# A change to a kernel

A Trainium2 kernel in raw Bass. Each change is traced through the code before it is run; then its result is given, and at the end why.

## The inputs

The reference program's inputs, by name, type and shape:

~~~text
L0_attn_x: float32 [16, 1024, 256]
L0_attn_W_ret: float32 [256, 256]
L0_attn_b_ret: float32 [256]
L0_attn_ln1_scale: float32 [256]
L0_attn_ln1_bias: float32 [256]
L0_attn_W1: float32 [256, 1024]
L0_attn_b1: float32 [1024]
L0_attn_W2: float32 [1024, 256]
L0_attn_b2: float32 [256]
L0_attn_ln2_scale: float32 [256]
L0_attn_ln2_bias: float32 [256]
L0_ffn_W_fc: float32 [1024, 256]
L0_ffn_ln_w: float32 [1024]
L0_ffn_ln_b: float32 [1024]
L0_ffn_W_proj: float32 [256, 1024]
~~~

## The kernel

This version passes the check below. Parts that the changes do not touch are left out, as marked.

~~~python
from contextlib import ExitStack
import concourse.bass as bass
from concourse import mybir
F32 = mybir.dt.float32
F16 = mybir.dt.float16
U32 = mybir.dt.uint32
ALU = mybir.AluOpType
ACT = mybir.ActivationFunctionType
AX_X = mybir.AxisListType.X
P = 128
H = 256
F = 1024
KC = H // P
FC = F // P
TILES = 4
TOK = TILES * P
HALF = 512
NG = 4
LAG = 2
LAG2 = 3
EARLY1 = 1
EARLY = 2
SQ = 3
NORM_SCALE = 2.0 ** 10
PART_SCALE = 2.0 ** 14
GATE_SCALE = 2.0 ** 6
EPS = 1e-5
class Step:
    def __init__(self, pair, offset):
        self.pair, self.offset = pair, offset
    def shift(self, n):
        return Step(self.pair, self.offset + n)
    @property
    def parity(self):
        return self.offset % 2
    def value(self, per, n):
        return self.pair * (2 * per) + (self.offset * per + n)
def preln_retention_ffn_ternary_kernel(nc, x, W_ret, b_ret, ln1_scale, ln1_bias, W1, b1, W2, b2,
                                       ln2_scale, ln2_bias, W_fc, ln_w, ln_b, W_proj, out):
    B, S, _ = x.shape
    BLOCKS = B * S // TOK
# ... lines 42 to 44 left out
    with ExitStack() as ctx:
        def sb(name, shape, dt=F32):
            return ctx.enter_context(nc.sbuf_tensor(name, shape, dt))
        def sem(name):
            return ctx.enter_context(nc.semaphore(name))
# ... lines 50 to 61 left out
        gate_col = sb("gate_col", [P, FC])
        ident, ones = sb("ident", [P, P]), sb("ones", [P, P])
        halves = sb("halves", [P, TOK])
        expo = sb("expo", [P, TILES])
        abs_sum = sb("abs_sum", [P, 2])
        thr, nthr = sb("thr", [P, 2]), sb("nthr", [P, 2])
# ... lines 68 to 70 left out
        w1_peak, w1_inv = sb("w1_peak", [P, KC]), sb("w1_inv", [P, KC])
        ret_scale, w1_scale, w2_scale, gate_back = (sb(n, [P, 1]) for n in
                                                    ("ret_scale", "w1_scale", "w2_scale", "gate_back"))
        x_in, x_bias = sb("x_in", [P, 2, TILES, H]), sb("x_bias", [P, 2, TILES, H])
        x0, hs, xhat = sb("x0", [P, TILES, H]), sb("hs", [P, TILES, H]), sb("xhat", [P, TILES, H])
        h_res = sb("h_res", [P, 2, TILES, H])
        z = sb("z", [P, TILES, H])
        x1, x2 = sb("x1", [P, 2, TILES, H]), sb("x2", [P, TILES, H])
        g2 = sb("g2", [P, FC, TOK])
        square = sb("square", [P, SQ, TOK])
        g_sum = sb("g_sum", [P, 2, TOK])
        y = sb("y", [P, 2, TILES, H])
        x0T_hi, x0T_lo = sb("x0T_hi", [P, KC, TOK], F16), sb("x0T_lo", [P, KC, TOK], F16)
        xhT_hi, xhT_lo = sb("xhT_hi", [P, KC, TOK], F16), sb("xhT_lo", [P, KC, TOK], F16)
# ... lines 85 to 88 left out
        def over(buffer, pattern, **sizes):
            return buffer[:].rearrange(pattern, **sizes)
        scratch = [g2[:, 4 * n:4 * n + 4].rearrange("p c n -> p (c n)") for n in range(2)]
        qproj_f = over(y, "p s t n -> p (s t) n")
        w2_raw = over(x1, "p s t n -> p (s t) n")
        lhs_bc = [buffer[:].bitcast(F32).rearrange("p c (e n) -> p (c e) n", n=P)[:, 0:FC] for buffer in (g2T_hi, g2T_lo)]
        LN = ("x", "h", "z", "1")
        bn = {n: sb(f"bn_{n}", [P, TILES, 6]) for n in LN}
        mv = {n: sb(f"mv_{n}", [P, TILES, 2]) for n in LN}
        neg_mean = {n: sb(f"neg_mean_{n}", [P, TILES]) for n in LN}
        var_eps = {n: sb(f"var_eps_{n}", [P, TILES]) for n in LN + ("g",)}
        rstd = {n: sb(f"rstd_{n}", [P, TILES]) for n in LN + ("g",)}
        g_back = sb("g_back", [P, TILES])
        neg_mean_g, mean_sq, mean2 = (sb(n, [P, TILES]) for n in ("neg_mean_g", "mean_sq", "mean2"))
        acc = [ctx.enter_context(nc.psum_tensor(f"acc{j}", [P, 2, H], F32)) for j in range(2)]
        ring = [ctx.enter_context(nc.psum_tensor(f"ring{j}", [P, HALF], F32)) for j in range(NG)]
        front = [ctx.enter_context(nc.psum_tensor(f"front{j}", [P, HALF], F32)) for j in range(2)]
        loaded = {n: sem(f"loaded_{n}") for n in ("W_ret", "W1", "W2", "W_fc_proj", "b_ret", "b1", "ln", "rows")}
        pool_setup, dve_setup, act_setup, pe_setup = (sem(n) for n in
                                                      ("pool_setup", "dve_setup", "act_setup", "pe_setup"))
        x_loaded, y_stored = [sem("x_loaded0"), sem("x_loaded1")], [sem("y_stored0"), sem("y_stored1")]
        bn_done = {n: sem(f"bn_done_{n}") for n in LN}
        mv_done = {n: sem(f"mv_done_{n}") for n in LN}
        st_ready = {n: sem(f"st_ready_{n}") for n in LN + ("g",)}
        rs_done = {n: sem(f"rs_done_{n}") for n in LN + ("g",)}
        x0_ready, xbias_ready = sem("x0_ready"), sem("xbias_ready")
        x0_transposed, x0_hi, x0_lo = sem("x0_transposed"), sem("x0_hi"), sem("x0_lo")
        gates_ready, tanh_ready, scan_ready = sem("gates_ready"), sem("tanh_ready"), sem("scan_ready")
        ret_back, hs_ready = sem("ret_back"), sem("hs_ready")
        xhat_ready, hmul_done, hres_ready = sem("xhat_ready"), sem("hmul_done"), sem("hres_ready")
# ... lines 119 to 121 left out
        zn_done, zmul_done, x1_ready = sem("zn_done"), sem("zmul_done"), sem("x1_ready")
        x2_ready, x1b_ready, gback_ready = sem("x2_ready"), sem("x1b_ready"), sem("gback_ready")
        x2_transposed, x2_hi, x2_lo = sem("x2_transposed"), sem("x2_hi"), sem("x2_lo")
        up2, gelu2 = sem("up2"), sem("gelu2")
        g2_hi, g2_lo, squared = sem("g2_hi"), sem("g2_lo"), sem("squared")
        g_added, sq_added = sem("g_added"), sem("sq_added")
        g_totals, g_means, g_diff = sem("g_totals"), sem("g_means"), sem("g_diff")
        down2, centred, y_ready = sem("down2"), sem("centred"), sem("y_ready")
        block = ctx.enter_context(nc.Block())
        def steps(engine, step, start, first):
            for k in range(start, first):
                step(Step(0, k))
            last = BLOCKS - 2
            with engine.Fori(0, (last - first) // 2) as pair:
                step(Step(pair, first), middle=True)
                step(Step(pair, first + 1), middle=True)
            for k in range(last, BLOCKS + 2):
                step(Step(0, k))
        def wait_alone(engine, past, past_value, semaphore, value):
            if not isinstance(value, int):
                engine.compute_val(value)
            engine.wait_ge(past, past_value)
            engine.wait_ge(semaphore, value)
        def at(k, middle, n):
            return not middle and k.offset == n
        def runs(k, middle, shift):
            return middle or 0 <= k.offset + shift < BLOCKS
        def add_chunk(engine, b, n, c, src, slots, done, added):
            engine.wait_ge(done, b.value(FC, c + 1))
            if c > 1:
                engine.wait_ge(added, b.value(FC - 1, c - 1))
            engine.tensor_tensor(g_sum[:, n], src[:, 0] if c == 1 else g_sum[:, n], src[:, c % slots], ALU.add)\
                .then_inc(added, 1)
        def half_pairs(b):
            return b.pair + b.offset // 2
        @block.sync
        def _(sp):
            def load(k):
                sp.dma_start(x_in[:, k.parity], x_flat[bass.ts(k.value(1, 0), TOK), :]
                             .rearrange("(t p) d -> p t d", p=P)).then_inc(x_loaded[k.parity], 16)
            load(Step(0, 0))
            for dst, src, name in ((wret_raw, W_ret, "W_ret"), (w1_raw, W1, "W1"), (w2_raw, W2, "W2")):
                sp.dma_start(dst[:], src.rearrange("(c p) d -> p c d", p=P)).then_inc(loaded[name], 16)
            load(Step(0, 1))
            for dst, src in ((wfc_raw, W_fc), (wproj_raw, W_proj)):
                sp.dma_start(dst[:], src.rearrange("(c p) d -> p c d", p=P)).then_inc(loaded["W_fc_proj"], 16)
            def step(k, middle=False):
                if runs(k, middle, 3) and runs(k, middle, 1):
                    sp.wait_ge(xbias_ready, k.shift(1).value(1, 1))
                    load(k.shift(3))
                if runs(k, middle, -2):
                    b = k.shift(-2)
                    sp.wait_ge(y_ready, b.value(1, 1))
                    sp.dma_start(out_flat[bass.ts(b.value(1, 0), TOK), :].rearrange("(t p) d -> p t d", p=P),
                                 y[:, b.parity]).then_inc(y_stored[b.parity], 16)
            for k in range(-1, 3):
                step(Step(0, k))
            with sp.Fori(0, (BLOCKS - 3 - 3) // 2) as pair:
                step(Step(pair, 3), middle=True)
                step(Step(pair, 4), middle=True)
            for k in range(BLOCKS - 3, BLOCKS + 2):
                step(Step(0, k))
            for s in y_stored:
                sp.wait_ge(s, 16 * BLOCKS // 2)
        @block.gpsimd
        def _(pool):
            pool.memset(ident[:], 0.0).then_inc(pool_setup, 1)
            pool.memset(ones[:], 1.0).then_inc(pool_setup, 1)
            pool.memset(halves[:], 0.5).then_inc(pool_setup, 1)
            pool.memset(expo[:], -0.5).then_inc(pool_setup, 1)
            pool.wait_ge(pool_setup, 4)
            pool.affine_select(out=ident[:], in_=ident[:], compare_op=ALU.not_equal, fill=1.0,
                               base=0, pattern=[[-1, P]], channel_multiplier=1).then_inc(pool_setup, 1)
            def over_partitions(n0, n1, count):
                pool.wait_ge(dve_setup, count)
                pool.partition_all_reduce(peak_all[:, n0:n1], peak[:, n0:n1], P, bass.bass_isa.ReduceOp.max)\
                    .then_inc(pool_setup, 1)
            def inverse_root(n, b):
                pool.wait_ge(st_ready[n], b.value(1, 1))
                pool.tensor_tensor(rstd[n][:], var_eps[n][:], expo[:], ALU.pow).then_inc(rs_done[n], 1)
                wait_alone(pool, pool_setup, 5, rs_done[n], b.value(1, 1))
            def normalise(dst, src, n, done):
                for t in range(TILES):
                    last = pool.tensor_scalar(dst[:, t], src[:, t], neg_mean[n][:, t:t + 1],
                                              rstd[n][:, t:t + 1], ALU.add, ALU.mult)
                last.then_inc(done, 1)
            def over_tiles(row):
                return row[:, None, :].to_broadcast([P, TILES, H])
            def step(k, middle=False):
                if runs(k, middle, -2):
                    b = k.shift(-2)
                    inverse_root("g", b)
                    pool.tensor_scalar(g_back[:], rstd["g"][:], gate_back[:, 0:1], None, ALU.mult)\
                        .then_inc(gback_ready, 1)
                if runs(k, middle, -1):
                    b = k.shift(-1)
                    inverse_root("1", b)
                    normalise(x2, x1[:, b.parity], "1", x2_ready)
                    pool.wait_ge(x2_ready, b.value(1, 1))
                    if not middle and b.offset == 0:
                        pool.wait_ge(dve_setup, SETUP_END)
                    pool.tensor_tensor(x1[:, b.parity], x1[:, b.parity], over_tiles(bp_row), ALU.add)\
                        .then_inc(x1b_ready, 1)
                if runs(k, middle, 1):
                    b = k.shift(1)
                    if at(k, middle, -1):
                        pool.wait_ge(x_loaded[0], 16)
                        pool.wait_ge(loaded["rows"], 16 * 5)
                    pool.tensor_tensor(x_bias[:, b.parity], x_in[:, b.parity], over_tiles(bias2_row), ALU.add)\
                        .then_inc(xbias_ready, 1)
                    inverse_root("h", b)
                    normalise(xhat, hs, "h", xhat_ready)
                if runs(k, middle, 2):
                    b = k.shift(2)
                    inverse_root("x", b)
                    normalise(x0, x_in[:, b.parity], "x", x0_ready)
                if at(k, middle, -1):
                    over_partitions(4, 5, B1_PEAK)
                    pool.wait_ge(dve_setup, ROWS)
                if runs(k, middle, 1):
                    b = k.shift(1)
                    pool.wait_ge(xhat_ready, b.value(1, 1))
                    pool.tensor_tensor(h_res[:, b.parity], xhat[:], over_tiles(s1_row), ALU.mult)\
                        .then_inc(hmul_done, 1)
                    pool.wait_ge(hmul_done, b.value(1, 1))
                    pool.tensor_tensor(h_res[:, b.parity], h_res[:, b.parity], over_tiles(hbias_row), ALU.add)\
                        .then_inc(hres_ready, 1)
                if runs(k, middle, -1):
                    for c in range(1, FC):
                        add_chunk(pool, k.shift(-1), 1, c, square, SQ, squared, sq_added)
                if runs(k, middle, 0):
                    inverse_root("z", k)
                    normalise(x1[:, k.parity], z, "z", zn_done)
                    pool.wait_ge(zn_done, k.value(1, 1))
                    pool.tensor_tensor(x1[:, k.parity], x1[:, k.parity], over_tiles(s2_row), ALU.mult)\
                        .then_inc(zmul_done, 1)
                    pool.wait_ge(zmul_done, k.value(1, 1))
                    pool.tensor_tensor(x1[:, k.parity], x1[:, k.parity], x_bias[:, k.parity], ALU.add)\
                        .then_inc(x1_ready, 1)
            over_partitions(0, 1, 1)
# ... lines 262 to 265 left out
        def _(act):
            cols = ((bret_col, b_ret, "b_ret"), (s1_col, ln1_scale, "b1"), (bias1_col, ln1_bias, "b1"),
                    (b1_col, b1, "b1"), (lnw_col, ln_w, "ln"), (lnb_col, ln_b, "ln"))
            rows = ((s1_row, ln1_scale), (hbias_row, ln1_bias), (b2_row, b2), (s2_row, ln2_scale),
                    (bias2_row, ln2_bias))
            for dst, src, name in cols:
                with nc.allow_non_contiguous_dma("a few hundred elements, once"):
                    act.dma_start(dst[:], src.rearrange("(c p) -> p c", p=P)).then_inc(loaded[name], 16)
            for dst, src in rows:
                act.dma_start(dst[:], src.partition_broadcast(P)).then_inc(loaded["rows"], 16)
            act.wait_ge(loaded["W_ret"], 16)
            act.wait_ge(dve_setup, RET_SCALES)
            act.activation(wret_hi[:], wret_raw[:], ACT.Copy, scale=part_inv[:, 0:1]).then_inc(act_setup, 1)
            def weights_high():
                act.wait_ge(dve_setup, W_SCALES)
                act.wait_ge(loaded["W1"], 16)
                for kc in range(KC):
                    act.activation(w1_hi[:, kc], w1_raw[:, kc], ACT.Copy, scale=w1_inv[:, kc:kc + 1])\
                        .then_inc(act_setup, 1)
                act.wait_ge(loaded["W2"], 16)
                act.activation(w2_hi[:], w2_raw, ACT.Copy, scale=part_inv[:, 2:3]).then_inc(act_setup, 1)
                act.wait_ge(loaded["W_fc_proj"], 16 * 2)
                for n, raw in enumerate((wfc_raw, wproj_raw)):
                    act.activation(scratch[n], raw[:].rearrange("p c d -> p (c d)"), ACT.Abs,
                                   accum_out=abs_sum[:, n:n + 1]).then_inc(act_setup, 1)
            def ternary_back(first, last):
                for n in range(first, last):
                    act.wait_ge(pe_setup, PE_SUMS + n + 1)
                    dst = (qfc[:, n // 2, (n % 2) * HALF:(n % 2 + 1) * HALF] if n < 4 else
                           qproj[:, 2 * (n - 4):2 * (n - 4) + 2].rearrange("p c d -> p (c d)"))
                    act.activation(dst, front[n % 2][:], ACT.Copy).then_inc(act_setup, 1)
            def high_parts(b, dst, transposed, done):
                for m in range(KC):
                    act.wait_ge(transposed, b.value(KC, m + 1))
                    act.activation(dst[:, m], front[m][:], ACT.Copy).then_inc(done, 1)
            def gelu_second(b, c):
                act.wait_ge(up2, b.value(FC, c + 1))
                act.activation(g2[:, c], ring[c % NG][:], ACT.Gelu, scale=1.0 / NORM_SCALE).then_inc(gelu2, 1)
            def gelu_and_high(k, c):
                g = ring[c % NG]
                act.wait_ge(up1, k.value(FC, c + 1))
                act.activation(g[:], g[:], ACT.Gelu_apprx_tanh, bias=b1_col[:, c:c + 1],
                               scale=w1_scale[:, 0:1]).then_inc(gelu1, 1)
                act.wait_ge(gelu1, k.value(FC, c + 1))
                act.activation(g1T_hi[:, c], g[:], ACT.Copy, scale=part_inv[:, 4:5]).then_inc(g1_hi, 1)
            def step(k, middle=False):
                if at(k, middle, 0):
                    act.wait_ge(dve_setup, ALL_SCALES)
                for c in range(FC):
                    if runs(k, middle, 0):
                        gelu_and_high(k, c)
                    if at(k, middle, 0) and c == 6:
                        ternary_back(0, 2)
                    if at(k, middle, 0) and c == 7:
                        ternary_back(2, 8)
                        act.wait_ge(act_setup, ACT_BANKS)
                        act.activation(qproj_f, qproj[:], ACT.Copy).then_inc(act_setup, 1)
                    if c == X0T_AT and runs(k, middle, 1):
                        high_parts(k.shift(1), x0T_hi, x0_transposed, x0_hi)
                    if c == GATES_AT and runs(k, middle, 1):
                        for m in range(KC):
                            act.wait_ge(gates_ready, k.shift(1).value(KC, m + 1))
                            act.activation(tanh[:, m], front[m][:], ACT.Tanh, bias=bret_col[:, m:m + 1],
                                           scale=ret_scale[:, 0:1]).then_inc(tanh_ready, 1)
                        if at(k, middle, -1):
                            weights_high()
                    if c == X2T_AT and runs(k, middle, -1):
                        high_parts(k.shift(-1), x2T_hi, x2_transposed, x2_hi)
                if runs(k, middle, -1):
                    gelu_second(k.shift(-1), 0)
                for c in range(FC):
                    if runs(k, middle, -1):
                        b = k.shift(-1)
                        if c + 1 < FC:
                            gelu_second(b, c + 1)
                        act.wait_ge(gelu2, b.value(FC, c + 1))
                        act.activation(g2T_hi[:, c], g2[:, c], ACT.Copy, scale=gate_col[:, c:c + 1])\
                            .then_inc(g2_hi, 1)
                        if c >= SQ:
                            act.wait_ge(sq_added, b.value(FC - 1, max(c - SQ, 1)))
                        act.activation(square[:, c % SQ], g2[:, c], ACT.Square).then_inc(squared, 1)
                    if c == XHAT_AT and runs(k, middle, 1):
                        high_parts(k.shift(1), xhT_hi, xh_transposed, xh_hi)
            steps(act, step, -1, 2)
        @block.vector
        def _(dve):
            count = [0]
            def link(instruction):
                count[0] += 1
                instruction.then_inc(dve_setup, 1)
                dve.wait_ge(dve_setup, count[0])
            def largest(n, src):
                link(dve.tensor_reduce(out=peak[:, n:n + 1], in_=src, axis=AX_X, op=ALU.max,
                                       apply_absolute_value=True))
            def powers(n0, n1):
                link(dve.tensor_scalar(peak_all[:, n0:n1], peak_all[:, n0:n1], 2.0 ** -60, None, ALU.max))
                link(dve.tensor_single_scalar(pow2[:, n0:n1].bitcast(U32), peak_all[:, n0:n1].bitcast(U32),
                                              0x7F800000, ALU.bitwise_and))
                link(dve.reciprocal(ipow2[:, n0:n1], pow2[:, n0:n1]))
                link(dve.tensor_scalar(part_inv[:, n0:n1], ipow2[:, n0:n1], PART_SCALE, None, ALU.mult))
# ... lines 366 to 408 left out
            def bias_scales():
                dve.wait_ge(pe_setup, PE_BIAS)
                link(dve.tensor_tensor(b1_col[:], ring[1][:, 0:FC], b1_col[:], ALU.add))
                largest(4, b1_col[:])
                assert count[0] == B1_PEAK
                dve.wait_ge(pool_setup, 8)
                link(dve.scalar_tensor_tensor(peak_all[:, 4:5], peak_all[:, 1:2], float(H), peak_all[:, 4:5],
                                              ALU.mult, ALU.add))
                powers(4, 5)
                link(dve.tensor_scalar(w2_scale[:], pow2[:, 2:3], pow2[:, 4:5], None, ALU.mult))
                link(dve.tensor_scalar(w2_scale[:], w2_scale[:], PART_SCALE ** -2, None, ALU.mult))
                assert count[0] == ALL_SCALES
            def thresholds():
                dve.wait_ge(pe_setup, PE_SUMS)
                link(dve.tensor_scalar(thr[:], ring[3][:, 0:2], 0.5 / (H * F), 0.5e-6, ALU.mult, ALU.add))
                link(dve.tensor_scalar(nthr[:], thr[:], -1.0, None, ALU.mult))
                assert count[0] == THRESHOLDS
            def below(n):
                flat = (wfc_raw, wproj_raw)[n][:].rearrange("p c d -> p (c d)")
                link(dve.tensor_scalar(scratch[n], flat, nthr[:, n:n + 1], None, ALU.is_lt))
            def above(n):
                flat = (wfc_raw, wproj_raw)[n][:].rearrange("p c d -> p (c d)")
                link(dve.scalar_tensor_tensor(flat, flat, thr[:, n:n + 1], scratch[n], ALU.is_gt, ALU.subtract))
                assert count[0] == (TERNARY_FC, TERNARY_PROJ)[n]
            def broadcast(n):
                for c in range(FC):
                    link(dve.tensor_scalar(lhs_bc[n][:, c], ones[:], (gate_col, lnb_col)[n][:, c:c + 1],
                                           None, ALU.mult))
            setup_parts = {(-1, X0T_AT): [ffn_scales], (-1, RET_AT): [weights_low],
                           (0, 0): [thresholds, lambda: below(0)], (0, 1): [lambda: above(0)],
                           (0, 2): [lambda: below(1)], (0, 4): [lambda: above(1)],
                           (0, 6): [lambda: broadcast(0)], (0, 7): [lambda: broadcast(1)]}
            def statistics(n, b, src, var_scale, eps):
                for t in range(TILES):
                    last = dve.bn_stats(bn[n][:, t], src[:, t])
                last.then_inc(bn_done[n], 1)
                wait_alone(dve, dve_setup, 1, bn_done[n], b.value(1, 1))
                for t in range(TILES):
                    last = dve.bn_aggr(mv[n][:, t], bn[n][:, t])
                last.then_inc(mv_done[n], 1)
                dve.wait_ge(mv_done[n], b.value(1, 1))
                dve.tensor_scalar(neg_mean[n][:], mv[n][:, :, 0], -1.0, None, ALU.mult)
                dve.tensor_scalar(var_eps[n][:], mv[n][:, :, 1], var_scale, eps, ALU.mult, ALU.add)\
                    .then_inc(st_ready[n], 1)
            def statistics_x(b):
                dve.wait_ge(x_loaded[b.parity], half_pairs(b) * 16 + 16)
                statistics("x", b, x_in[:, b.parity], NORM_SCALE ** -2, EPS * NORM_SCALE ** -2)
            def low_parts(b, dst_hi, dst_lo, hi_done, lo_done):
                for m in range(KC):
                    dve.wait_ge(hi_done, b.value(KC, m + 1))
                    dve.tensor_tensor(dst_lo[:, m], front[m][:], dst_hi[:, m], ALU.subtract).then_inc(lo_done, 1)
            def finish(b, middle):
                dve.wait_ge(g_totals, b.value(2, 1))
                dve.tensor_scalar(neg_mean_g[:], front[0][:, 0:TILES], -1.0 / F, None, ALU.mult).then_inc(g_means, 1)
                dve.wait_ge(g_means, b.value(3, 1))
                if middle or b.offset >= 2:
                    dve.wait_ge(y_stored[b.parity], half_pairs(b) * 16)
                dve.wait_ge(down2, b.value(1, 1))
                for t in range(TILES):
                    last = dve.scalar_tensor_tensor(y[:, b.parity, t], cs_row[:], neg_mean_g[:, t:t + 1],
                                                    acc[t // 2][:, t % 2], ALU.mult, ALU.add)
                last.then_inc(centred, 1)
            def variance_g(b):
                dve.wait_ge(g_totals, b.value(2, 2))
                dve.tensor_scalar(mean_sq[:], front[1][:, 0:TILES], 1.0 / F, EPS, ALU.mult, ALU.add)\
                    .then_inc(g_means, 1)
                dve.tensor_tensor(mean2[:], neg_mean_g[:], neg_mean_g[:], ALU.mult).then_inc(g_means, 1)
                dve.wait_ge(g_means, b.value(3, 3))
                dve.tensor_tensor(mean2[:], mean_sq[:], mean2[:], ALU.subtract).then_inc(g_diff, 1)
                dve.wait_ge(g_diff, b.value(1, 1))
                dve.tensor_scalar(var_eps["g"][:], mean2[:], EPS, None, ALU.max).then_inc(st_ready["g"], 1)
            def finish_out(b):
                dve.wait_ge(gback_ready, b.value(1, 1))
                dve.wait_ge(x1b_ready, b.value(1, 1))
                dve.wait_ge(centred, b.value(1, 1))
                for t in range(TILES):
                    last = dve.scalar_tensor_tensor(y[:, b.parity, t], y[:, b.parity, t], g_back[:, t:t + 1],
                                                    x1[:, b.parity, t], ALU.mult, ALU.add)
                last.then_inc(y_ready, 1)
            def step(k, middle=False):
                if runs(k, middle, -2):
                    finish(k.shift(-2), middle)
                    variance_g(k.shift(-2))
                for c in range(FC):
                    if runs(k, middle, 0):
                        dve.wait_ge(g1_hi, k.value(FC, c + 1))
                        dve.scalar_tensor_tensor(g1T_lo[:, c], ring[c % NG][:], part_inv[:, 4:5], g1T_hi[:, c],
                                                 ALU.mult, ALU.subtract).then_inc(g1_lo, 1)
                    if c == FINISH_AT and runs(k, middle, -2):
                        finish_out(k.shift(-2))
                    if c == X0T_AT and runs(k, middle, 1):
                        low_parts(k.shift(1), x0T_hi, x0T_lo, x0_hi, x0_lo)
                    if c == GATES_AT and runs(k, middle, 1):
                        b = k.shift(1)
                        for m in range(KC):
                            dve.wait_ge(tanh_ready, b.value(KC, m + 1))
                            first = b.parity == 0
                            dve.tensor_tensor_scan(ret[:, b.parity, m], halves[:], tanh[:, m],
                                                   -2.0 if first else ret[:, 0, m, TOK - 1:TOK],
                                                   ALU.mult, ALU.add).then_inc(scan_ready, 1)
                    if c == STAT1_AT and runs(k, middle, -1):
                        b = k.shift(-1)
                        dve.wait_ge(x1_ready, b.value(1, 1))
                        statistics("1", b, x1[:, b.parity], NORM_SCALE ** -2, EPS * NORM_SCALE ** -2)
                    if c == RET_AT and runs(k, middle, 1):
                        b = k.shift(1)
                        for j in range(2):
                            dve.wait_ge(ret_back, b.value(2, j + 1))
                            dve.scalar_tensor_tensor(hs[:, 2 * j:2 * j + 2].rearrange("p t d -> p (t d)"),
                                                     front[j][:], NORM_SCALE / 4,
                                                     x0[:, 2 * j:2 * j + 2].rearrange("p t d -> p (t d)"),
                                                     ALU.mult, ALU.add).then_inc(hs_ready, 1)
                        dve.wait_ge(hs_ready, b.value(2, 2))
                        statistics("h", b, hs, NORM_SCALE ** -2, EPS)
                    if c == X2T_AT and runs(k, middle, -1):
                        low_parts(k.shift(-1), x2T_hi, x2T_lo, x2_hi, x2_lo)
                    if c == STATX_AT and runs(k, middle, 2):
                        statistics_x(k.shift(2))
                    if not middle:
# ... lines 528 to 534 left out
                if runs(k, middle, 0):
                    dve.wait_ge(down1, k.value(1, 1))
                    dve.wait_ge(hres_ready, k.value(1, 1))
                    for j in range(2):
                        dve.scalar_tensor_tensor(z[:, 2 * j:2 * j + 2], acc[j][:], w2_scale[:, 0:1],
                                                 h_res[:, k.parity, 2 * j:2 * j + 2], ALU.mult, ALU.add)\
                            .then_inc(z_ready, 1)
                for c in range(FC):
                    if runs(k, middle, -1):
# ... lines 544 to 547 left out
                        dve.scalar_tensor_tensor(g2T_lo[:, c], g2[:, c], gate_col[:, c:c + 1],
                                                 g2T_hi[:, c], ALU.mult, ALU.subtract).then_inc(g2_lo, 1)
                    if c == XHAT_AT and runs(k, middle, 1):
                        low_parts(k.shift(1), xhT_hi, xhT_lo, xh_hi, xh_lo)
                    if c == STATZ_AT and runs(k, middle, 0):
                        dve.wait_ge(z_ready, k.value(2, 2))
                        statistics("z", k, z, 1.0, EPS)
                if at(k, middle, -1):
                    bias_scales()
            dve.wait_ge(loaded["W_ret"], 16)
            largest(0, wret_raw[:].rearrange("p c n -> p (c n)"))
            statistics_x(Step(0, 0))
            retention_weights()
            steps(dve, step, -1, 4)
        @block.tensor
        def _(pe):
            def transposes(src, done, totals_of=None):
                for m in range(KC):
                    if totals_of:
                        pe.wait_ge(g_means, totals_of.value(3, m + 1))
                    for t in range(TILES):
                        last = pe.transpose(front[m][:, t * P:(t + 1) * P], src[:, t, m * P:(m + 1) * P], ident[:])
                    last.then_inc(done, 1)
            def bias_products(c0, c1):
                pe.wait_ge(loaded["W1"], 16)
                pe.wait_ge(loaded["b1"], 16 * 3)
                for c in range(c0, c1):
                    for kc in range(KC):
                        last = pe.matmul(ring[1][:, c:c + 1], w1_raw[:, kc, c * P:(c + 1) * P],
                                         bias1_col[:, kc:kc + 1], start=(kc == 0), stop=(kc == KC - 1))
                if c1 == FC:
                    last.then_inc(pe_setup, 1)
            def ternary_transposes(n):
                if n == 0:
# ... lines 582 to 586 left out
                for i in range(4):
                    if n < 4:
                        kc, c = n // 2, 4 * (n % 2) + i
                        src = wfc_raw[:, c, kc * P:(kc + 1) * P]
                    else:
                        c, kc = 2 * (n - 4) + i // KC, i % KC
                        src = wproj_raw[:, kc, c * P:(c + 1) * P]
                    last = pe.transpose(front[n % 2][:, i * P:(i + 1) * P], src, ident[:])
                last.then_inc(pe_setup, 1)
            def ternary_rows():
                pe.wait_ge(act_setup, ACT_BANKS + 1)
                pe.wait_ge(dve_setup, BROADCASTS)
                pe.wait_ge(z_ready, 2)
                for n in range(2):
                    for c in range(FC):
                        last = pe.matmul(acc[n][:, 0], lhs_bc[n][:, c], qproj_f[:, c],
                                         start=(c == 0), stop=(c == FC - 1))
                last.then_inc(pe_setup, 1)
                pe.wait_ge(dve_setup, SETUP_END)
            def products(dst, parts, first=True, last=True, **kw):
                for n, (lhsT, rhs) in enumerate(parts):
                    mm = pe.matmul(dst, lhsT, rhs, start=first and n == 0, stop=last and n == len(parts) - 1, **kw)
                return mm
            def up_first(k, c):
                cols = slice(c * P, (c + 1) * P)
                products(ring[c % NG][:], [
                    p for kc in range(KC) for p in ((w1_hi[:, kc, cols], xhT_hi[:, kc]),
                                                    (w1_hi[:, kc, cols], xhT_lo[:, kc]),
                                                    (w1_lo[:, kc, cols], xhT_hi[:, kc]))]).then_inc(up1, 1)
            def down_first(k, c):
                pe.wait_ge(g1_lo, k.value(FC, c + 1))
                for t in range(TILES):
                    cols = slice(t * P, (t + 1) * P)
                    mm = products(acc[t // 2][:, t % 2], ((g1T_hi[:, c, cols], w2_hi[:, c]),
                                                          (g1T_hi[:, c, cols], w2_lo[:, c]),
                                                          (g1T_lo[:, c, cols], w2_hi[:, c])),
                                  first=c == 0 and t % 2 == 0, last=c == FC - 1, skip_group_check=True)
                if c == FC - 1:
                    mm.then_inc(down1, 1)
            def up_second(b, c):
                if c >= NG:
                    pe.wait_ge(gelu2, b.value(FC, c - NG + 1))
                products(ring[c % NG][:], [
                    (qfc[:, kc, c * P:(c + 1) * P], part[:, kc])
                    for kc in range(KC) for part in (x2T_hi, x2T_lo)]).then_inc(up2, 1)
            def totals(b, n):
                pe.wait_ge((g_added, sq_added)[n], b.value(FC - 1, FC - 1))
                for t in range(TILES):
                    last = pe.matmul(front[n][:, t:t + 1], g_sum[:, n, t * P:(t + 1) * P],
                                     ones[:, 0:1], start=t == 0, stop=True, skip_group_check=True)
                last.then_inc(g_totals, 1)
            def down_second(b, c):
                pe.wait_ge(g2_lo, b.value(FC, c + 1))
                for t in range(TILES):
                    cols = slice(t * P, (t + 1) * P)
                    mm = products(acc[t // 2][:, t % 2], ((g2T_hi[:, c, cols], qproj[:, c]),
                                                          (g2T_lo[:, c, cols], qproj[:, c])),
                                  first=c == 0 and t % 2 == 0, last=c == FC - 1, skip_group_check=True)
                if c == FC - 1:
                    mm.then_inc(down2, 1)
            def starts_early(k, middle):
                return middle or k.offset > 1
            def step(k, middle=False):
# ... lines 650 to 653 left out
                for c in range(FC + LAG):
                    if at(k, middle, 0) and c in (1, 3):
                        pe.wait_ge(dve_setup, B1_PEAK if c == 1 else THRESHOLDS)
                    if c < FC and runs(k, middle, 0) and not (c < EARLY1 and starts_early(k, middle)):
                        up_first(k, c)
                    if c >= LAG and runs(k, middle, 0):
                        if c == LAG and (middle or k.offset >= 2):
                            pe.wait_ge(centred, k.shift(-2).value(1, 1))
                        if at(k, middle, 0) and c == LAG:
                            pe.wait_ge(dve_setup, W2_PARTS)
                        if at(k, middle, 1) and c == LAG:
                            ternary_rows()
                        down_first(k, c - LAG)
                    if c in TOTALS_AT and runs(k, middle, -2):
                        totals(k.shift(-2), TOTALS_AT.index(c))
                    if c == X0T_AT and runs(k, middle, 1):
                        pe.wait_ge(x0_ready, k.shift(1).value(1, 1))
                        transposes(x0, x0_transposed, k.shift(-2) if runs(k, middle, -2) else None)
                    if c == GATES_AT and runs(k, middle, 1):
                        if at(k, middle, -1):
                            pe.wait_ge(dve_setup, RET_PARTS)
                        pe.wait_ge(x0_lo, k.shift(1).value(KC, KC))
                        for m in range(KC):
                            cols = slice(m * P, (m + 1) * P)
                            products(front[m][:], [
                                p for kc in range(KC) for p in ((wret_hi[:, kc, cols], x0T_hi[:, kc]),
                                                                (wret_hi[:, kc, cols], x0T_lo[:, kc]),
                                                                (wret_lo[:, kc, cols], x0T_hi[:, kc]))])\
                                .then_inc(gates_ready, 1)
                        if at(k, middle, -1):
                            bias_products(0, FC // 2)
                    if c == RET_AT and runs(k, middle, 1):
                        b = k.shift(1)
                        pe.wait_ge(scan_ready, b.value(KC, KC))
                        for t in range(TILES):
                            for m in range(KC):
                                mm = pe.transpose(front[t // 2][:, (t % 2) * H + m * P:(t % 2) * H + (m + 1) * P],
                                                  ret[:, b.parity, m, t * P:(t + 1) * P], ident[:])
                            if t % 2:
                                mm.then_inc(ret_back, 1)
                        if at(k, middle, -1):
                            bias_products(FC // 2, FC)
                    if c == X2T_AT and runs(k, middle, -1):
                        if runs(k, middle, 1):
                            pe.wait_ge(hs_ready, k.shift(1).value(2, 2))
                        pe.wait_ge(x2_ready, k.shift(-1).value(1, 1))
                        transposes(x2, x2_transposed)
                    if at(k, middle, 0) and c >= FC - 2:
                        ternary_transposes(2 * (c - FC + 2))
                        ternary_transposes(2 * (c - FC + 2) + 1)
                    ahead = c - (FC + LAG - 1 - EARLY)
                    if 0 <= ahead < EARLY and runs(k, middle, -1):
                        if ahead == 0:
                            pe.wait_ge(x2_lo, k.shift(-1).value(KC, KC))
                        up_second(k.shift(-1), ahead)
                for c in range(EARLY, FC + LAG2):
                    if runs(k, middle, -1):
                        if c < FC:
                            up_second(k.shift(-1), c)
                        if c >= LAG2:
# ... lines 714 to 720 left out
                            down_second(k.shift(-1), c - LAG2)
                    if c == XHAT_AT and runs(k, middle, 1):
                        if at(k, middle, 0):
                            pe.wait_ge(act_setup, ACT_BANKS)
                        pe.wait_ge(xhat_ready, k.shift(1).value(1, 1))
                        transposes(xhat, xh_transposed)
                        if at(k, middle, -1):
                            pe.wait_ge(act_setup, ACT_SUMS)
                            pe.matmul(ring[3][:, 0:2], ones[:], abs_sum[:], start=True, stop=True)\
                                .then_inc(pe_setup, 1)
            pe.wait_ge(pool_setup, 5)
            steps(pe, step, -1, 2)
X0T_AT, GATES_AT, STAT1_AT, RET_AT, X2T_AT = 1, 3, 2, 5, 6
TOTALS_AT = (0, 1)
FINISH_AT, STATX_AT = 3, 4
XHAT_AT, STATZ_AT = 2, 7
RET_SCALES = 7
RET_PARTS = RET_SCALES + 1
W_PEAKS = RET_PARTS + 2 + 3
W_SCALES = W_PEAKS + 4 + 4
W1_PARTS = W_SCALES + KC
W2_PARTS = W1_PARTS + 1
ROWS = W2_PARTS + 2
B1_PEAK = ROWS + 2
ALL_SCALES = B1_PEAK + 1 + 4 + 2
THRESHOLDS = ALL_SCALES + 2
TERNARY_FC = THRESHOLDS + 2
TERNARY_PROJ = TERNARY_FC + 2
BROADCASTS = TERNARY_PROJ + 2 * FC
SETUP_END = BROADCASTS + 2
ACT_SUMS = 1 + KC + 1 + 2
ACT_BANKS = ACT_SUMS + 8
PE_BIAS = 1
PE_SUMS = 2
PE_ROWS = PE_SUMS + 8 + 1
_INS = ["L0_attn_x", "L0_attn_W_ret", "L0_attn_b_ret", "L0_attn_ln1_scale", "L0_attn_ln1_bias", "L0_attn_W1",
        "L0_attn_b1", "L0_attn_W2", "L0_attn_b2", "L0_attn_ln2_scale", "L0_attn_ln2_bias", "L0_ffn_W_fc",
        "L0_ffn_ln_w", "L0_ffn_ln_b", "L0_ffn_W_proj"]
_OUTS = [((16, 1024, 256), "float32")]
def kernel(**inputs):
# ... lines 761 to 766 left out
    for name in _INS:
        a = _np.ascontiguousarray(inputs[name])
        arrays[f"in_{name}_dram"] = a
        args.append(nc.dram_tensor(f"in_{name}_dram", a.shape, _mybir.dt.from_np(a.dtype), kind="ExternalInput").ap())
    for i, (shape, dtype) in enumerate(_OUTS):
        dt = _mybir.dt.from_np(_np.dtype(dtype))
        args.append(nc.dram_tensor(f"out_{i}_dram", shape, dt, kind="ExternalOutput").ap())
# ... lines 774 to 778 left out
~~~

## The check

Each version is built for the chip and then run in the instruction-level simulator with its race detector on. The run must end, and the outputs must be finite and agree with the reference within bounds. A version can fail by a data race, a semaphore race, a deadlock, NaN or inf, wrong values, a read of memory that it has not written, or a refusal by the build. The simulator fills memory that was never written with NaN and refuses most reads of bytes that still belong to an earlier tile.

## Change 1, to the kernel above

~~~diff
--- before.py
+++ after.py
@@ -99,6 +99,7 @@
         var_eps = {n: sb(f"var_eps_{n}", [P, TILES]) for n in LN + ("g",)}
         rstd = {n: sb(f"rstd_{n}", [P, TILES]) for n in LN + ("g",)}
         g_back = sb("g_back", [P, TILES])
+        g_total = sb("g_total", [P, 2, TILES])
         neg_mean_g, mean_sq, mean2 = (sb(n, [P, TILES]) for n in ("neg_mean_g", "mean_sq", "mean2"))
         acc = [ctx.enter_context(nc.psum_tensor(f"acc{j}", [P, 2, H], F32)) for j in range(2)]
         ring = [ctx.enter_context(nc.psum_tensor(f"ring{j}", [P, HALF], F32)) for j in range(NG)]
@@ -208,11 +209,6 @@
             def over_tiles(row):
                 return row[:, None, :].to_broadcast([P, TILES, H])
             def step(k, middle=False):
-                if runs(k, middle, -2):
-                    b = k.shift(-2)
-                    inverse_root("g", b)
-                    pool.tensor_scalar(g_back[:], rstd["g"][:], gate_back[:, 0:1], None, ALU.mult)\
-                        .then_inc(gback_ready, 1)
                 if runs(k, middle, -1):
                     b = k.shift(-1)
                     inverse_root("1", b)
@@ -229,6 +225,13 @@
                         pool.wait_ge(loaded["rows"], 16 * 5)
                     pool.tensor_tensor(x_bias[:, b.parity], x_in[:, b.parity], over_tiles(bias2_row), ALU.add)\
                         .then_inc(xbias_ready, 1)
+                if runs(k, middle, -2):
+                    b = k.shift(-2)
+                    inverse_root("g", b)
+                    pool.tensor_scalar(g_back[:], rstd["g"][:], gate_back[:, 0:1], None, ALU.mult)\
+                        .then_inc(gback_ready, 1)
+                if runs(k, middle, 1):
+                    b = k.shift(1)
                     inverse_root("h", b)
                     normalise(xhat, hs, "h", xhat_ready)
                 if runs(k, middle, 2):
@@ -457,10 +460,15 @@
                 for m in range(KC):
                     dve.wait_ge(hi_done, b.value(KC, m + 1))
                     dve.tensor_tensor(dst_lo[:, m], front[m][:], dst_hi[:, m], ALU.subtract).then_inc(lo_done, 1)
+            def row_sums(b, n):
+                dve.wait_ge(g_totals, b.value(2, n + 1))
+                dve.tensor_reduce(out=g_total[:, n], in_=front[n][:].rearrange("p (t n) -> p t n", n=P),
+                                  axis=AX_X, op=ALU.add).then_inc(g_means, 1)
             def finish(b, middle):
-                dve.wait_ge(g_totals, b.value(2, 1))
-                dve.tensor_scalar(neg_mean_g[:], front[0][:, 0:TILES], -1.0 / F, None, ALU.mult).then_inc(g_means, 1)
-                dve.wait_ge(g_means, b.value(3, 1))
+                row_sums(b, 0)
+                dve.wait_ge(g_means, b.value(5, 1))
+                dve.tensor_scalar(neg_mean_g[:], g_total[:, 0], -1.0 / F, None, ALU.mult).then_inc(g_means, 1)
+                dve.wait_ge(g_means, b.value(5, 2))
                 if middle or b.offset >= 2:
                     dve.wait_ge(y_stored[b.parity], half_pairs(b) * 16)
                 dve.wait_ge(down2, b.value(1, 1))
@@ -469,11 +477,11 @@
                                                     acc[t // 2][:, t % 2], ALU.mult, ALU.add)
                 last.then_inc(centred, 1)
             def variance_g(b):
-                dve.wait_ge(g_totals, b.value(2, 2))
-                dve.tensor_scalar(mean_sq[:], front[1][:, 0:TILES], 1.0 / F, EPS, ALU.mult, ALU.add)\
-                    .then_inc(g_means, 1)
+                row_sums(b, 1)
                 dve.tensor_tensor(mean2[:], neg_mean_g[:], neg_mean_g[:], ALU.mult).then_inc(g_means, 1)
-                dve.wait_ge(g_means, b.value(3, 3))
+                dve.wait_ge(g_means, b.value(5, 4))
+                dve.tensor_scalar(mean_sq[:], g_total[:, 1], 1.0 / F, EPS, ALU.mult, ALU.add).then_inc(g_means, 1)
+                dve.wait_ge(g_means, b.value(5, 5))
                 dve.tensor_tensor(mean2[:], mean_sq[:], mean2[:], ALU.subtract).then_inc(g_diff, 1)
                 dve.wait_ge(g_diff, b.value(1, 1))
                 dve.tensor_scalar(var_eps["g"][:], mean2[:], EPS, None, ALU.max).then_inc(st_ready["g"], 1)
@@ -488,12 +496,13 @@
             def step(k, middle=False):
                 if runs(k, middle, -2):
                     finish(k.shift(-2), middle)
-                    variance_g(k.shift(-2))
                 for c in range(FC):
                     if runs(k, middle, 0):
                         dve.wait_ge(g1_hi, k.value(FC, c + 1))
                         dve.scalar_tensor_tensor(g1T_lo[:, c], ring[c % NG][:], part_inv[:, 4:5], g1T_hi[:, c],
                                                  ALU.mult, ALU.subtract).then_inc(g1_lo, 1)
+                    if c == VARIANCE_AT and runs(k, middle, -2):
+                        variance_g(k.shift(-2))
                     if c == FINISH_AT and runs(k, middle, -2):
                         finish_out(k.shift(-2))
                     if c == X0T_AT and runs(k, middle, 1):
@@ -561,10 +570,8 @@
             steps(dve, step, -1, 4)
         @block.tensor
         def _(pe):
-            def transposes(src, done, totals_of=None):
+            def transposes(src, done):
                 for m in range(KC):
-                    if totals_of:
-                        pe.wait_ge(g_means, totals_of.value(3, m + 1))
                     for t in range(TILES):
                         last = pe.transpose(front[m][:, t * P:(t + 1) * P], src[:, t, m * P:(m + 1) * P], ident[:])
                     last.then_inc(done, 1)
@@ -632,8 +639,7 @@
             def totals(b, n):
                 pe.wait_ge((g_added, sq_added)[n], b.value(FC - 1, FC - 1))
                 for t in range(TILES):
-                    last = pe.matmul(front[n][:, t:t + 1], g_sum[:, n, t * P:(t + 1) * P],
-                                     ones[:, 0:1], start=t == 0, stop=True, skip_group_check=True)
+                    last = pe.transpose(front[n][:, t * P:(t + 1) * P], g_sum[:, n, t * P:(t + 1) * P], ident[:])
                 last.then_inc(g_totals, 1)
             def down_second(b, c):
                 pe.wait_ge(g2_lo, b.value(FC, c + 1))
@@ -664,11 +670,17 @@
                         if at(k, middle, 1) and c == LAG:
                             ternary_rows()
                         down_first(k, c - LAG)
-                    if c in TOTALS_AT and runs(k, middle, -2):
-                        totals(k.shift(-2), TOTALS_AT.index(c))
+                    if c == 0 and runs(k, middle, -2):
+                        totals(k.shift(-2), 0)
+                    if c == VARIANCE_AT and runs(k, middle, -2):
+                        if runs(k, middle, 1):
+                            pe.wait_ge(tanh_ready, k.shift(1).value(KC, KC))
+                        totals(k.shift(-2), 1)
                     if c == X0T_AT and runs(k, middle, 1):
+                        if runs(k, middle, -2):
+                            pe.wait_ge(g_means, k.shift(-2).value(5, 1))
                         pe.wait_ge(x0_ready, k.shift(1).value(1, 1))
-                        transposes(x0, x0_transposed, k.shift(-2) if runs(k, middle, -2) else None)
+                        transposes(x0, x0_transposed)
                     if c == GATES_AT and runs(k, middle, 1):
                         if at(k, middle, -1):
                             pe.wait_ge(dve_setup, RET_PARTS)
@@ -684,6 +696,8 @@
                             bias_products(0, FC // 2)
                     if c == RET_AT and runs(k, middle, 1):
                         b = k.shift(1)
+                        if runs(k, middle, -2):
+                            pe.wait_ge(g_means, k.shift(-2).value(5, 4))
                         pe.wait_ge(scan_ready, b.value(KC, KC))
                         for t in range(TILES):
                             for m in range(KC):
@@ -730,10 +744,9 @@
                                 .then_inc(pe_setup, 1)
             pe.wait_ge(pool_setup, 5)
             steps(pe, step, -1, 2)
-X0T_AT, GATES_AT, STAT1_AT, RET_AT, X2T_AT = 1, 3, 2, 5, 6
-TOTALS_AT = (0, 1)
-FINISH_AT, STATX_AT = 3, 4
-XHAT_AT, STATZ_AT = 2, 7
+X0T_AT, GATES_AT, STAT1_AT, RET_AT, X2T_AT = 1,3,2,5,6
+VARIANCE_AT, FINISH_AT, STATX_AT = 4,7,7
+XHAT_AT, STATZ_AT = 2,7
 RET_SCALES = 7
 RET_PARTS = RET_SCALES + 1
 W_PEAKS = RET_PARTS + 2 + 3
~~~

### Trace

1. The hunks in order.
   - `g_total` [P, 2, TILES] is added in SBUF, 32 bytes per partition.
   - Pool: the `"g"` inverse root and `g_back` move from the head of the step to after `x_bias`, before `"h"`.
   - DVE: `row_sums(b, n)` reduces `front[n]` into `g_total[:, n]`. `finish` and `variance_g` read `g_total`, and `g_means` goes from 3 to 5 increments per block.
   - DVE: `variance_g` moves from before the c loop to c == 4.
   - PE: `transposes` loses its `g_means` waits.
   - PE: `totals` uses four transposes that fill all of `front[n]`.
   - PE: `totals(.,1)` moves from c == 1 to c == 4, behind `tanh_ready` if `runs(k, middle, 1)`.
   - PE: X0T waits `g_means` 5,1 and RET waits 5,4, both under the same kind of guard.
   - Constants: FINISH_AT goes 3 to 7, STATX_AT 4 to 7, and VARIANCE_AT = 4 is new.

2. Arithmetic and legality. `g_sum[:, n]` holds features on partitions and tokens on the free axis. Four 128x128 fp32 transposes put tokens on partitions, 128 partial sums per t. `"p (t n) -> p t n"` reduced over X gives [P, 4], the per-token totals in the layout that `neg_mean_g[:, t:t+1]` needs. One output is 512 fp32 columns, exactly one bank, and VectorE may read PSUM. `ident` is finished by `pool_setup` 5. Values are sound.

3. Counts of `g_means` for block b: reduce 0 gives 1, `neg_mean_g` 2, reduce 1 gives 3, the square of the mean 4, `mean_sq` 5. Block 0 ends at 5 and block 1 at 10, matching `value(5, n)`. The wait for 4 covers reduce 1 before `mean_sq` reads `g_total[:, 1]`, and the wait for 5 covers the subtraction. All increments come from DVE. Closed.

4. Does moving `"g"` on Pool deadlock? At step k Pool needs `"1"` (DVE c == 2), then `"g"` (c == 4), then `"h"` (c == 5), then `"x"` (c == 7). DVE at c == 7 runs `finish_out` before `statistics_x`, and it needs `gback_ready`, which Pool gives before `"h"`. PE at c == 4 needs `tanh_ready`. ACT gives that at c == 3, needing `up1` for chunk 3, already issued by PE at c == 3. DVE at c == 4 then gets `g_totals` 2. No cycle.

5. Is shared data still protected with the later `finish_out`? It reads `x1[:, b.parity]` for k-2. Pool rewrites that parity in the `"z"` part of step k, after `st_ready["z"]`, which DVE raises in its second loop, behind `finish_out`. `g_sum[:, 1]` is rewritten by Pool's `add_chunk` of k-1 after `"g"` of k-2. That follows DVE's reduce 1, which waited for the PE totals. `g_back` is rewritten only after `st_ready["g"]`, behind the previous `finish_out`. All close.

6. Banks `front[0]` and `front[1]` in a middle step, say k = 10. PE c == 0 fills `front[0]` for block 8. X0T at c == 1 waits `g_means` value(5, 1), so reduce 0 has completed. Gates at c == 3 refill both. Totals 1 at c == 4 waits both tanh reads. RET at c == 5 waits value(5, 4), so reduce 1 of block 8 has completed before `front[1]` is overwritten. X2T at c == 6 waits `hs_ready` for block 11, raised after DVE reads the RET result. The middle trips are ordered.

7. The last trips, where guards drop. The shape (16, 1024, 256) gives BLOCKS = 16 * 1024 / 512 = 32. At k = 31 `runs(k, middle, 1)` asks for 32 < 32 and is false, while shifts 0, -1 and -2 are true. PE at k = 31:
   - c == 0: totals(29, 0) into `front[0]`;
   - c == 4: totals(29, 1) into `front[1]`, with no tanh wait, none being needed;
   - c == 5: the RET block is skipped, and with it the wait for `g_means` value(5, 4);
   - c == 6: X2T for block 30, whose `hs_ready` wait is also skipped, leaving `pe.wait_ge(x2_ready, k.shift(-1).value(1, 1))`, then transposes into `front[0]` and `front[1]`.

8. Does `x2_ready` of block 30 imply that DVE has read `front[1]` for block 29? Pool raises it after `inverse_root("1", b)`, whose `st_ready["1"]` comes from DVE at STAT1_AT = 2. `variance_g` now runs at c == 4, later in the DVE stream. Pool's `"g"` part, which would have depended on it, now comes after the `"1"` part. So `x2_ready` implies reduce 0 (in `finish`, before the loop) but not reduce 1. `front[0]` is safe; `front[1]` is not covered by this wait.

9. Does another PE wait before X2T cover it? At c == 6 `down_first(31, 4)` waits `g1_lo` value(8, 5). DVE raises that with its chunk 4 instruction, printed before `if c == VARIANCE_AT`, so it fires ahead of `row_sums(b, 1)`. At c == 5 `down_first` waits only for chunk 3. The `centred` wait at c == LAG belongs to `finish`. `up_first` has no wait of its own. Nothing in PE's c = 4 to 6 waits on `g_means` 3 or 4 or on `st_ready["g"]`. The omitted PE lines 650 to 653 stand at the head of the step, before totals(29, 1) is even written, so they cannot order its later read.

10. Does the opposite direction help? DVE waits `g_totals` value(2, 2), so its reduce starts after totals 1 lands, but nothing prevents the next PE write from reaching the bank first or meanwhile. The Trainium skill's PSUM page says a TensorE write and a VectorE read in one bank and quadrant at once raise a collision, and that the engines need a semaphore between them. The pair is PE's block 30 transpose write and DVE's `tensor_reduce` read of block 29, over all 512 columns of `front[1]`.

11. k = 32 repeats it with fewer waits. Shift 0 is false, so no `g1_lo` wait remains; totals(30, 1) at c == 4 is followed by X2T of block 31 at c == 6 behind only `x2_ready`. At k = 33 shift -1 is false and no X2T follows. Before the change `variance_g` stood before the loop, hence before STAT1, and `x2_ready` carried the order.

12. Weighing. The sums, the counts, the Pool order and the middle steps hold. One fault stands: at steps 31 and 32 the overwrite of `front[1]` is not ordered after the reduce that reads it. It needs no special schedule to be unordered, so a race detector should report it, before any wrong value is compared. The forecast is a data race on a PSUM bank.

Verdict before the run: it fails with a data race (chance of passing: 4 in 100).

### Result

The version failed with a data race.

~~~text
PsumBankConflict: PSUM bank conflict (core 0): PE WRITE(front1) and the earlier DVE READ(front1) both use PSUM bank 7, partitions 0-31, and nothing orders them: the earlier instruction is DVE instruction #2842 and engine PE is only synchronized with DVE instructions through #2841.
Prior Instruction I-2701 : DVE TensorReduce wait:S[g_totals]>=60 out=[dt.float32@g_total_set+4:[[8, 128], [1, 4]]] in=[dt.float32@front1_set:[[512, 128], [128, 4], [1, 128]]] op=AluOpType.add axis=AxisListType.X  update:S[g_means]++1
Current Instruction I-4726 :  PE Matmult out=[dt.float32@front1_set:[[512, 128], [1, 128]]] in=[dt.float32@ident_set:[[128, 128], [1, 128]], dt.float32@x2_set+128:[[1024, 128], [1, 128]]] start_tensor_calc=True stop_tensor_calc=True is_transpose=True tile_size=(128, 128) tile_position=(0, 0) 
~~~

## Trying a fix

Steps 7 to 10 found this fault. `S[g_totals]>=60` is `value(2, 2)` of block 29, so I-2701 is `row_sums(b, 1)` at step 31; I-4726 is the X2T transpose of block 30 into `front1`, bank 7. A repair must make PE wait for that reduce before X2T wherever RET is skipped.

~~~diff
--- before.py
+++ after.py
@@ -711,4 +711,6 @@
                         if runs(k, middle, 1):
                             pe.wait_ge(hs_ready, k.shift(1).value(2, 2))
+                        elif runs(k, middle, -2):
+                            pe.wait_ge(g_means, k.shift(-2).value(5, 4))
                         pe.wait_ge(x2_ready, k.shift(-1).value(1, 1))
                         transposes(x2, x2_transposed)
~~~

At steps 31 and 32 X2T now waits for the fourth `g_means` increment, which follows reduce 1; the fifth comes only behind DVE's own wait for the fourth. `totals` at c == 4 precedes the new wait in PE order, and DVE's `variance_g` needs nothing from X2T, so no cycle forms. Earlier steps keep their RET wait. The remaining risk is a second fault among the left-out lines or the later `finish_out`, which this race stopped short of showing. Chance of passing: 90 in 100.

The patched version passed the check.

The pass confirms that the added `g_means` wait closes the race and brings no deadlock in the simulator; the patched version was not run on a chip. The patch cures the fault. The `elif` acts at steps 31 and 32 only. It gives up any overlap of X2T there with reduce 1 and with the square of the mean, since it waits for the fourth increment where the third would cover the read.

## Why change 1 failed

The deciding rule is in the message and in the Trainium skill's PSUM page: a TensorE write and a VectorE read of one bank and quadrant must be kept apart by a semaphore, and an overlap raises a collision and corrupts the read. In the passing kernel `variance_g` stood before the loop, so `x2_ready` carried the order. A chip is therefore exposed; whether the two overlap in time there was not tested.

The trace in hindsight. The forecast was right, and by the right cause. Steps 7 to 9 decided it, and they hold.

Step 9 touched the omitted PE lines only to note that they stand before totals(29, 1) is issued, which the printed order supports. The step 32 repeat in step 11 was not reached by the failing run; the patched version puts the new wait there too. The pass also supports steps 2 to 6 on counts, values and absence of a deadlock, within the simulator.

To carry over. When a read of a PSUM bank is moved later in one engine's stream, recheck every later overwrite of that bank by another engine, in every kind of loop trip. That includes the first and last trips, where guards such as `runs(k, middle, 1)` can drop the waits. Ask whether some wait that remains before the overwrite implies that the moved read has completed.
